# A change to a kernel

A Trainium2 kernel in raw Bass. Each change is traced through the code before it is run; then its result is given, and at the end why.

## The inputs

From the reference program:

~~~python
kernel_name = 'mk_prb_d2_jaxref_r8_587b2d'
~~~

The reference program's inputs, by name, type and shape:

~~~text
L0_attn_query: float32 [4, 1024, 128]
L0_attn_key: float32 [4, 256, 128]
L0_attn_value: float32 [4, 256, 128]
L0_attn_in_proj_weight: float32 [384, 128]
L0_attn_out_proj_weight: float32 [128, 128]
L0_ffn_w_gate: float32 [352, 128]
L0_ffn_w_up: float32 [352, 128]
L0_ffn_w_down: float32 [128, 352]
L1_attn_Wq: float32 [128, 128]
L1_attn_Wk: float32 [128, 128]
L1_attn_Wv: float32 [128, 128]
L1_attn_Wo: float32 [128, 128]
L1_attn_bo: float32 [128]
L1_attn_Wconv: float32 [128, 128, 3]
L1_ffn_gate_w: float32 [128, 8]
L1_ffn_bias: float32 [8]
L1_ffn_up_w: float32 [8, 128, 512]
L1_ffn_up_b: float32 [8, 512]
L1_ffn_down_w: float32 [8, 512, 128]
L1_ffn_down_b: float32 [8, 128]
L1_ffn_sw_up: float32 [128, 512]
L1_ffn_sb_up: float32 [512]
L1_ffn_sw_down: float32 [512, 128]
L1_ffn_sb_down: float32 [128]
~~~

## The kernel

This version passes the check below. Parts that the changes do not touch are left out, as marked.

~~~python
from contextlib import ExitStack
import concourse.bass as bass
from concourse import mybir
ALU = mybir.AluOpType
ACT = mybir.ActivationFunctionType
F32 = mybir.dt.float32
BF16 = mybir.dt.bfloat16
F32R = mybir.dt.float32r
I32 = mybir.dt.int32
U32 = mybir.dt.uint32
AX = mybir.AxisListType
P = 128
B, T, E = 4, 1024, 128
H, D = 16, 8
TILES = B * T // P
CHUNK = 512
CHUNKS = B * T // CHUNK
CT = CHUNK // P
# ... lines 19 to 22 left out
EXPERTS, HID = 8, 512
HT = HID // P
# ... lines 25 to 35 left out
START = 1
# ... lines 37 to 42 left out
COUNTS = {
# ... lines 44 to 47 left out
    "ffn": """
        operand_cleared gate_up_done silu_done hidden_steps magic_done hq_ready hq_turned hqt_copied down_done y_added""",
    "attention": """
        banks_filled banks_read split_steps maxima_stored scores_t_ready
        exp_done unseen_zeroed pv_done v_staged o_copied inverse_done""",
    "between": """
        o_staged o_turned ot_copied projected x_added stats_done moment_steps root_steps xn_ready
        xn_turned xnt_copied rows_kept xnt_saved q_projected q_copied split_steps q_stored logits_done conv_done
        conv_copied k_projected k_copied v_projected v_copied k_stored router_steps sigmoid_done
        conv_split""",
    "plan": """
# ... lines 59 to 65 stand in the diff
SLOT_TILES = (B * T * TOPK - EXPERTS) // CHUNK + EXPERTS
SLOTS = SLOT_TILES * CHUNK
ROW = E + 2
NOWHERE = 1 << 24
HALF = HT * P
BLOCK = 4 * HALF
CUTS = 2 * (EXPERTS + 1)
BATCH_CUTS = CUTS // (B - 1)
BATCH_SENDS = TOPK * TILES // B
SENDS_EACH = BATCH_SENDS // GROUPS
WR, XR, YR = 4, 6, 4
EARLY = 2
# ... lines 78 to 83 left out
def fp4_scales(eng, x, amax, scale, inverse, step, base, scale_free=None):
    eng.tensor_reduce(amax, x, AX.X, ALU.max, apply_absolute_value=True).then_inc(step, 1)
    eng.wait_ge(step, base + 1)
    if scale_free is not None:
        eng.wait_ge(*scale_free)
    eng.tensor_scalar(scale, amax, 1.0 / 6.0, 1e-12, ALU.mult, ALU.max).then_inc(step, 1)
# ... lines 90 to 92 left out
    eng.tensor_scalar(inverse, amax, 1.0 - 2.0 ** -23, None, ALU.mult).then_inc(step, 1)
    eng.wait_ge(step, base + 4)
def fp4_round(eng, x, v, m, inverse, step, base):
    wide = [x.shape[0], x.shape[1], FPB]
    eng.tensor_tensor(v, x, inverse.unsqueeze(2).broadcast_to(wide), ALU.mult).then_inc(step, 1)
# ... lines 98 to 100 left out
    eng.tensor_scalar(m, m, 1.0, MAGIC, ALU.max, ALU.mult).then_inc(step, 1)
    eng.wait_ge(step, base + 3)
    eng.tensor_tensor(v, v, m, ALU.add).then_inc(step, 1)
# ... lines 104 to 107 left out
def moments(dve, stats, mean, var, tmp, step, base):
    n_half = P // 2
    dve.tensor_tensor(mean, stats[:, :, 1], stats[:, :, 4], ALU.add).then_inc(step, 1)
    dve.tensor_tensor(tmp, stats[:, :, 1], stats[:, :, 4], ALU.subtract).then_inc(step, 1)
    dve.tensor_tensor(var, stats[:, :, 2], stats[:, :, 5], ALU.add).then_inc(step, 1)
    dve.wait_ge(step, base + 3)
    dve.tensor_scalar(mean, mean, 0.5, None, ALU.mult).then_inc(step, 1)
    dve.scalar_tensor_tensor(tmp, tmp, 0.25, tmp, ALU.mult, ALU.mult).then_inc(step, 1)
    dve.wait_ge(step, base + 5)
    dve.scalar_tensor_tensor(var, var, 1.0 / (2 * n_half), tmp, ALU.mult, ALU.add).then_inc(step, 1)
def split_parts(pool, x, rest, parts, step, base, passed):
    pool.tensor_scalar(parts[:, 0, :], x, 1.0, 0.0, ALU.mult, ALU.add).then_inc(step, 1)
# ... lines 120 to 122 left out
    pool.tensor_scalar(parts[:, 1, :], rest, 1.0, 0.0, ALU.mult, ALU.add).then_inc(step, 1)
# ... lines 124 to 154 left out
def first_projection(nc, io, sb, dram):
    with ExitStack() as ctx:
        def tmp(name, shape, dt=F32):
            return ctx.enter_context(nc.sbuf_tensor(name, shape, dt))
        def sem(name):
            return ctx.enter_context(nc.semaphore(name))
        def bank(name):
            return ctx.enter_context(nc.psum_tensor(name, [P, 512], F32))
# ... lines 163 to 166 left out
        NB = CHUNK // FPB
        xn = [tmp(f"n_xn{i}", [P, CHUNK]) for i in range(2)]
        xv, xm, xq = (tmp(n, [P, CHUNK]) for n in ("n_v", "n_m", "n_xq"))
        am, sc, inv = (tmp(n, [P, NB]) for n in ("n_am", "n_sc", "n_inv"))
# ... lines 171 to 182 left out
        BT = T // P
        s = sb["counts"]["project"]
        blocks = lambda a: a[:, :].rearrange("p (a b) -> p a b", b=FPB)
        X = sb["x"]
        block = ctx.enter_context(nc.Block())
        @block.sync
        def _(sp):
            x_view = io["x"].rearrange("b (g p) e -> p (b g) e", p=P)
            for b in range(B):
                tiles = slice(b * T // P, (b + 1) * T // P)
                sp.dma_start(X[:, tiles, :], x_view[:, tiles, :]).then_inc(x_in[b], 16)
                if b == 0:
                    sp.dma_start(sb["wqkv"][:, :], io["wqkv"]).then_inc(qkv_in, 16)
# ... lines 196 to 206 left out
        def _(pool):
            def root(b):
                tiles = slice(b * BT, (b + 1) * BT)
                pool.wait_ge(moment_steps, 6 * (b + 1))
                pool.tensor_scalar(var[:, tiles], var[:, tiles], 1.0, EPS, ALU.mult, ALU.add).then_inc(root_steps, 1)
# ... lines 212 to 238 left out
            pool.iota(sb["iota8i"][:, :], [[1, EXPERTS]], base=0, channel_multiplier=0).then_inc(built, 1)
            pool.iota(sb["home"][:, :, :], [[B * T, TOPK], [P, TILES]], base=0, channel_multiplier=1).then_inc(built, 1)
            pool.iota(sb["firsts_i"][:, :], [[CHUNK, SLOT_TILES]], base=0, channel_multiplier=0).then_inc(built, 1)
# ... lines 242 to 252 left out
            pool.memset(sb["empty_row"][:, E:E + 1].bitcast(I32), NOWHERE).then_inc(shaped, 1)
            pool.affine_select(out=sb["earlier"][:, :], in_=sb["earlier"][:, :], compare_op=ALU.is_ge, fill=0.0,
                               base=-1, pattern=[[1, P]], channel_multiplier=-1).then_inc(shaped, 1)
            pool.affine_select(out=sb["upto"][:, :, :], in_=sb["upto"][:, :, :], compare_op=ALU.is_ge, fill=0.0,
                               base=0, pattern=[[1, EXPERTS], [-1, EXPERTS]], channel_multiplier=0).then_inc(shaped, 1)
# ... lines 258 to 261 left out
        def _(dve):
            def statistics(b):
                tiles = slice(b * BT, (b + 1) * BT)
                dve.wait_ge(x_in[b], 16)
                for g in range(b * BT, (b + 1) * BT):
                    dve.bn_stats(stats[:, g, :], X[:, g, :]).then_inc(stats_done, 1)
                dve.wait_ge(stats_done, (b + 1) * BT)
                moments(dve, stats[:, tiles, :], sb["mean"][:, tiles], var[:, tiles], mtmp[:, tiles], moment_steps, 6 * b)
            def normalise(n):
# ... lines 271 to 275 left out
                for t in range(CT):
                    g = n * CT + t
                    dve.tensor_scalar(xn[n % 2][:, t * P:(t + 1) * P], X[:, g, :], sb["mean"][:, g:g + 1],
                                      sb["rstd"][:, g:g + 1], ALU.subtract, ALU.mult).then_inc(s["xn_ready"], 1)
            dve.memset(flat, 0.0).then_inc(w_zero, 1)
            def weights():
# ... lines 282 to 305 left out
        def _(pe):
# ... lines 307 to 320 left out
            def project(n):
# ... lines 322 to 324 left out
                for i, done in enumerate(("q_projected", "k_projected")):
                    pe.matmul(p_qk[n % 2][i][:, :], sb["wqkv"][:, i * E:(i + 1) * E], xnt[:, :],
                              start=True, stop=True, skip_group_check=True).then_inc(s[done], 1)
# ... lines 328 to 334 left out
            def take_off(n, part, copied):
                for i in range(2):
                    pe.wait_ge(s[copied], 2 * n + i + 1)
                    pe.matmul(p_qk[n % 2][i][:, :], sb["minus_identb"][:, :], parts[n % 2][i][:, part, :],
                              start=False, stop=True, skip_group_check=True).then_inc(s["rests_done"], 1)
            def turn_weights():
                pe.wait_ge(w_step, 10)
                pe.wait_ge(s["v_copied"], CHUNKS)
# ... lines 343 to 372 left out
        def _(act):
# ... lines 374 to 412 left out
            act.dma_start(flat[:, 6 * P:6 * P + INNER], io["w_down"]).then_inc(w_in, 16)
# ... lines 414 to 427 left out
def quantised_ffn(nc, sb, dram):
    with ExitStack() as ctx:
        def tmp(name, shape, dt=F32):
            return ctx.enter_context(nc.sbuf_tensor(name, shape, dt))
        def bank(name):
            return ctx.enter_context(nc.psum_tensor(name, [P, 512], F32))
        NB = INNER // FPB
# ... lines 435 to 439 left out
        am, inv = (tmp(n, [P, 2 * NB]) for n in ("f_am", "f_inv"))
# ... lines 441 to 455 left out
        def _(sp):
            store_qk(sp, sb, dram, CHUNKS - 1, 1)
            for par in range(2):
                sp.wait_ge(sb["counts"]["project"][f"q_stored{par}"], STORES * CHUNKS // 2)
                sp.wait_ge(sb["counts"]["project"][f"k_stored{par}"], STORES * CHUNKS // 2)
# ... lines 461 to 477 left out
        def _(pe):
# ... lines 479 to 496 left out
            def down(i):
# ... lines 498 to 508 left out
                last.then_inc(s["down_done"], 1)
# ... lines 510 to 518 left out
        def _(act):
# ... lines 520 to 526 left out
            def copy(i):
                if i >= 2:
                    act.wait_ge(s["down_done"], START + i - 1)
# ... lines 530 to 543 left out
            def add(i):
                act.wait_ge(s["down_done"], START + i + 1)
# ... lines 546 to 560 left out
        def _(dve):
            step = s["hidden_steps"]
            wide = [P, 2 * NB, FPB]
            def scale(i):
                if i:
                    dve.wait_ge(step, scaled(i - 1, QUOTIENT))
                for u in range(2):
                    dve.wait_ge(s["silu_done"], START + 2 * i + u + 1)
                    dve.tensor_tensor(flat(h)[:, u * INNER:(u + 1) * INNER], act_gate[:, u * INNER:(u + 1) * INNER],
                                      p_up[u][:, 0:INNER], ALU.mult).then_inc(step, 1)
# ... lines 571 to 577 left out
                dve.tensor_tensor(v, h[:, :, :], inv[:, :].unsqueeze(2).broadcast_to(wide), ALU.mult).then_inc(step, 1)
                dve.wait_ge(step, scaled(i, QUOTIENT))
                dve.tensor_scalar(m.bitcast(I32), v.bitcast(I32), EXPONENT, None, ALU.bitwise_and).then_inc(step, 1)
            def quantise(i):
                v, m = flat(hv[i % 2]), flat(hm[i % 2])
                dve.wait_ge(s["magic_done"], START + i + 1)
                dve.scalar_tensor_tensor(v, m, MAGIC, v, ALU.add, ALU.add).then_inc(step, 1)
                dve.wait_ge(step, rounded(i, ROUNDED))
                dve.scalar_tensor_tensor(v, v, -MAGIC, m, ALU.add, ALU.subtract).then_inc(step, 1)
# ... lines 587 to 591 left out
class Geometry:
    def __init__(self, layer):
        self.layer = layer
# ... lines 595 to 624 left out
    def order(self):
# ... lines 626 to 640 left out
        turns, outs, emptied, sums_free, before = [], [], [], 0, None
        while sums < units * S or outs:
            n, k, half = pairs // (2 * S), pairs // 2 % S, pairs % 2
            at = n + steps_share[k]
# ... lines 645 to 689 left out
            if what == "pair":
# ... lines 691 to 696 left out
                order.append(("pair", n, k, half))
# ... lines 698 to 700 left out
            if what == "weigh":
                pe = start + weigh_pe[sums % S]
                sums_end[sums] = pe + 2 * PASS_US
                m, st = sums // S, self.steps[sums % S]
                order.append(("weigh", m, sums % S, 0))
                if st["last"]:
                    act = sums_free = copied_end[m, st["c"]] = max(act, sums_end[sums]) + 4 * REDUCE_US
                    order.append(("end", m, st["c"], 0))
                    outs.append((m, st["c"]))
                sums += 1
            before = what
        return order
def counted_before(layer):
    geo = Geometry(0)
    units = B * GROUPS
    ends = T // CHUNK * units
    uses = sum(what in BANK_USES for what, *_ in geo.order())
    layer0 = dict(banks_filled=uses, banks_read=uses, split_steps=units * geo.split, maxima_stored=16 * units, scores_t_ready=2 * units * geo.S,
# ... lines 719 to 724 stand in the diff
    v_all = sb[f"v{layer}"]
    mask_s = [sb["mask_s0"][:, :]] if layer == 0 else [sb["mask_s1"][:, r, :] for r in range(STRIDE)]
    with ExitStack() as ctx:
        def tmp(name, shape, dt=F32):
            return ctx.enter_context(nc.sbuf_tensor(f"a{layer}_{name}", shape, dt))
        def sem(name):
            return ctx.enter_context(nc.semaphore(f"a{layer}_{name}"))
# ... lines 732 to 739 left out
        p_s = [ctx.enter_context(nc.psum_tensor(f"a{layer}_ps{i}", [P, 512], F32)) for i in range(BANKS)]
        p_st = [ctx.enter_context(nc.psum_tensor(f"a{layer}_pst{i}", [P, 2, 512], F32)) for i in range(2)]
        p_o = ctx.enter_context(nc.psum_tensor(f"a{layer}_po", [P, 512], F32))
        s, since = sb["counts"]["attention"], counted_before(layer)
        e = sb["counts"]["experts"]
        if layer == 0:
            raw = [tmp(f"raw{i}", [P, HALF]) for i in range(2)]
# ... lines 747 to 757 left out
        def cut_store(sp, b, i):
            sp.wait_ge(e["cut_done"], START + 2 * (BATCH_CUTS * b + i + 1))
            where = dram["weights"][b * BATCH_CUTS + i, :, :]
            sp.dma_start(where, parts[i % 2][:, :, :].rearrange("p a h -> p (a h)").bitcast(F32)).then_inc(e[f"cut_stored{i % 2}"], 16)
        def cut(pool, b, i):
            at = BATCH_CUTS * b + i
            wait_apart(pool, sb["raw_in"][i % 2], 16 * (BATCH_CUTS // 2 * b + i // 2 + 1), sb["passed"])
            wait_apart(pool, e[f"cut_stored{i % 2}"], START + 16 * (BATCH_CUTS // 2 * b + i // 2), sb["passed"])
            pool.tensor_scalar(parts[i % 2][:, 0, :], raw[i % 2][:, :], 1.0, 0.0, ALU.mult, ALU.add)\
                .then_inc(e["cut_done"], 1)
            pool.wait_ge(e["cut_done"], START + 2 * at + 1)
# ... lines 769 to 771 left out
        def _(sp):
            if layer == 1:
                store_q1(sp, sb, dram, B - 1, 1)
                store_k1(sp, sb, dram, B - 1)
                sp.wait_ge(sb["counts"]["between"]["q_stored"], START + STORES * CHUNKS)
                sp.wait_ge(sb["counts"]["between"]["k_stored"], START + STORES * B)
            use = 0
            for what, n, k, part in order:
                if what == "end" and layer == 0 and n < (B - 1) * GROUPS:
# ... lines 781 to 784 left out
                        if i < BATCH_CUTS and ends != 1:
                            raw_load(sp, b, i)
                if what == "turn_max":
                    sp.wait_ge(s["banks_read"], read(use))
                    sp.dma_start(sb["qp"][n % GROUPS][KROWS:KROWS + PARTS, :, :].rearrange("r j t -> r (j t)"),
                                 top_rows[:, :]).then_inc(s["maxima_stored"], 16)
                if what == "next_load":
# ... lines 792 to 797 stand in the diff
                kt, full = geo.key_tiles, geo.keys // P
                f0 = n % GROUPS * GH * D
                v0 = n // GROUPS * kt
                dst = sb["vh"][n % 2]
                last = pool.tensor_copy(dst[:, 0:full, :, 0:D],
                                        v_all[:, v0:v0 + full, f0:f0 + GH * D]
                                        .rearrange("p k (j d) -> p k j d", d=D))
# ... lines 805 to 811 left out
            def zero_unseen(n, k, half):
# ... lines 813 to 816 left out
                pool.affine_select(out=seen, in_=seen, compare_op=ALU.is_ge, fill=0.0, base=m0,
                                   pattern=[[0, 2], [1, mw]], channel_multiplier=-1 if layer == 0 else -STRIDE)\
                    .then_inc(s["unseen_zeroed"], 1)
            def send_row(at):
                choice, t = at // TILES, at % TILES
                if t == 0:
                    pool.wait_ge(sb["later_in"], 16 * (sb["later_loads"] + 4))
                    if choice:
                        pool.wait_ge(sb["rows_sent"], 16 * TILES * choice)
# ... lines 826 to 845 left out
        def _(pe):
# ... lines 847 to 850 left out
            def fill(n, k, use):
                f, slot = geo.fills[k], n % GROUPS
                if k == 0:
                    pe.wait_ge(sb["loaded"][slot], 16 * LOADS * (layer * B + n // GROUPS + 1))
# ... lines 855 to 878 left out
            def pair(n, k, half):
# ... lines 880 to 892 left out
            def weigh(n, k):
# ... lines 894 to 899 left out
                if st["mask"]:
                    pe.wait_ge(s["unseen_zeroed"], since["unseen_zeroed"] + 2 * (M * n + geo.masked.index(k) + 1))
                for j in range(GH):
                    last = pe.matmul(p_o[VW * j:VW * (j + 1), st["off"]:CHUNK], sb["vh"][n % 2][0:st["rows"], st["kt"], j, :],
                                     probs[local % RING][0:st["rows"], j, st["off"]:CHUNK],
                                     start=st["first"], stop=st["last"], tile_position=(0, VW * j),
                                     skip_group_check=True)
# ... lines 907 to 942 left out
        def _(dve):
# ... lines 944 to 946 left out
            def fill(n, k, use):
# ... lines 948 to 952 left out
                dve.tensor_reduce(out, scores, AX.X, ALU.max).then_inc(s["banks_read"], 1)
            def tail(n, use):
                base = geo.split * n
                top = tops[n % 2]
# ... lines 957 to 965 left out
                dve.scalar_tensor_tensor(top_rest[:, :, :], top[:, :, :], -1.0, top_parts[:, 0, :, :],
                                         ALU.mult, ALU.subtract).then_inc(s["split_steps"], 1)
# ... lines 968 to 1006 left out
def set_rows(pool, sb, choice):
    p = sb["counts"]["plan"]
    pool.tensor_copy(sb["rows"][:, :, E:E + 1].bitcast(I32), sb["home"][:, choice, :].unsqueeze(2)).then_inc(p["rows_set"], 1)
    pool.tensor_copy(sb["rows"][:, :, E + 1:E + 2], sb["gates"][:, :, choice].unsqueeze(2)).then_inc(p["rows_set"], 1)
    pool.wait_ge(p["rows_set"], START + 2 * choice + 2)
def between_layers(nc, sb, dram):
    BT = T // P
    KT = -(-KEYS1 // P)
    with ExitStack() as ctx:
        def tmp(name, shape, dt=F32):
            return ctx.enter_context(nc.sbuf_tensor("b_" + name, shape, dt))
        def bank(name):
            return ctx.enter_context(nc.psum_tensor("b_" + name, [P, 512], F32))
# ... lines 1020 to 1026 left out
        top, where = tmp("top", [P, BT, 8]), tmp("where", [P, BT, 8], U32)
# ... lines 1028 to 1030 left out
        upto, ends, base = tmp("upto", [P, EXPERTS, EXPERTS]), tmp("ends", [P, EXPERTS]), tmp("base", [P, EXPERTS])
# ... lines 1032 to 1034 left out
        p_t, p_y, p_xn, p_q, p_r, p_c, p_k, p_v = (bank(n) for n in "pt py pxn pq pr pc pk pv".split())
# ... lines 1036 to 1038 left out
        X = sb["x"]
# ... lines 1040 to 1051 left out
        def _(pool):
            def root(n):
                wait_apart(pool, s["moment_steps"], START + 6 * (n + 1), sb["passed"])
                pool.tensor_scalar(var[:, :], var[:, :], 1.0, EPS, ALU.mult, ALU.add).then_inc(s["root_steps"], 1)
# ... lines 1056 to 1089 left out
        def _(pe):
            def turn_o(n):
                pe.wait_ge(s["o_staged"], START + n + 1)
                pe.wait_ge(s["ot_copied"], START + n)
                for t in range(CT):
                    last = pe.transpose(p_t[:, t * P:(t + 1) * P], o_st[:, t * P:(t + 1) * P], sb["ident"][:, :])
                last.then_inc(s["o_turned"], 1)
            def project(n):
                pe.wait_ge(s["ot_copied"], START + n + 1)
                pe.wait_ge(s["x_added"], START + n)
# ... lines 1100 to 1102 left out
                last.then_inc(s["projected"], 1)
# ... lines 1104 to 1139 left out
            def rank():
                groups = (TILES + 1) * EXPERTS
                pe.wait_ge(s["router_steps"], START + RS * B)
                pe.wait_ge(s["x_added"], START + CHUNKS)
# ... lines 1144 to 1156 left out
        def _(act):
            def copy_o(n):
                act.wait_ge(s["o_turned"], START + n + 1)
                act.wait_ge(s["projected"], START + n)
                act.activation(o_t[:, :], p_t[:, :], ACT.Copy).then_inc(s["ot_copied"], 1)
# ... lines 1162 to 1197 left out
        def _(dve):
            def stage_o(n):
                dve.wait_ge(s["o_turned"], START + n)
# ... lines 1201 to 1204 left out
                dve.tensor_copy(sb["big"][:, bass.ds(n * CHUNK, CHUNK)],
                                xnt[:, c * CHUNK:(c + 1) * CHUNK]).then_inc(s["xnt_saved"], 1)
            def normalise(n, beside):
                tiles = bass.ds(n * CT, CT)
                dve.wait_ge(s["projected"], START + n + 1)
                dve.tensor_tensor(X[:, tiles, :], X[:, tiles, :], p_y[:, :].rearrange("p (t e) -> p t e", e=E), ALU.add)\
                    .then_inc(s["x_added"], 1)
                wait_apart(dve, s["x_added"], START + n + 1, sb["passed"])
# ... lines 1213 to 1236 left out
            def batch(b):
# ... lines 1238 to 1243 left out
                for t in range(BT):
                    dve.max(top[:, t, :], sig[:, t, :]).then_inc(step, 1)
                wait_apart(dve, step, START + base + 1 + BT, sb["passed"])
                for t in range(BT):
                    dve.max_index(where[:, t, :], top[:, t, :], sig[:, t, :]).then_inc(step, 1)
                at = base + 1 + 2 * BT
                dve.wait_ge(step, START + at)
                dve.tensor_copy(where_f[:, :, :], where[:, :, 0:2]).then_inc(step, 1)
                dve.tensor_tensor(den[:, :], top[:, :, 0], top[:, :, 1], ALU.add).then_inc(step, 1)
                dve.wait_ge(step, START + at + 2)
                wide = [P, BT, EXPERTS]
                iota = sb["iota8"][:, :].unsqueeze(1).broadcast_to(wide)
                tiles = bass.ds(b * BT, BT)
# ... lines 1257 to 1259 left out
                dve.tensor_scalar(den[:, :], den[:, :], 1e-6, None, ALU.add).then_inc(step, 1)
                wait_apart(dve, step, START + at + 5, sb["passed"])
                dve.reciprocal(den[:, :], den[:, :]).then_inc(step, 1)
                dve.tensor_tensor(sb["hot_sum"][:, tiles, :], hot, hot2, ALU.add).then_inc(step, 1)
                dve.wait_ge(step, START + at + 7)
                dve.tensor_tensor(sb["gates"][:, tiles, :], top[:, :, 0:TOPK],
                                  den[:, :].unsqueeze(2).broadcast_to([P, BT, TOPK]), ALU.mult).then_inc(step, 1)
            def place_tokens():
# ... lines 1268 to 1272 left out
                dve.tensor_scalar(counted[:, :], totals, float(CHUNK - 1), None, ALU.add).then_inc(step, 1)
# ... lines 1274 to 1278 left out
                dve.tensor_tensor(upto[:, :, :], sb["upto"][:, :, :],
                                  spread[:, :].unsqueeze(1).broadcast_to([P, EXPERTS, EXPERTS]), ALU.mult).then_inc(step, 1)
                dve.wait_ge(step, START + 4)
                dve.tensor_reduce(ends[:, :], upto[:, :, :], AX.X, ALU.add).then_inc(step, 1)
# ... lines 1283 to 1290 left out
                dve.tensor_reduce(expert_f[:, :], passed_by[:, :, :], AX.X, ALU.add).then_inc(step, 1)
                dve.wait_ge(step, START + 9)
                for i in range(TOPK):
                    dve.tensor_tensor(chosen[:, i, :, :], sb["hot"][:, i, :, :], place[:, :, :], ALU.mult).then_inc(step, 1)
                dve.tensor_scalar(sb["expert_of"][:, :], expert_f[:, :], float(EXPERTS - 1), None, ALU.min).then_inc(step, 1)
                dve.wait_ge(step, START + 12)
                dve.tensor_reduce(slot_f[:, :, :], chosen[:, :, :, :], AX.X, ALU.add).then_inc(step, 1)
                dve.wait_ge(step, START + 13)
                dve.tensor_copy(sb["slots"][:, :, :], slot_f[:, :, :]).then_inc(step, 1)
            dve.memset(sb["hot_sum"][:, TILES:TILES + 1, :], 0.0)
# ... lines 1301 to 1304 left out
def experts(nc, sb, dram, io, out):
    JOBS = CHUNKS + SLOT_TILES
    UPS = JOBS * HT
    BEHIND = 3
    with ExitStack() as ctx:
        def tmp(name, shape, dt=F32):
            return ctx.enter_context(nc.sbuf_tensor("e_" + name, shape, dt))
        def bank(name):
            return ctx.enter_context(nc.psum_tensor("e_" + name, [P, 512], F32))
        UR, RR, HR = 2, 3, 4
        x_parts = [[tmp(f"x{part}{i}", [P, CHUNK], F32R) for part in "ht"] for i in range(2)]
# ... lines 1316 to 1342 stand in the diff
            return j - EARLY if EARLY <= j < EARLY + SLOT_TILES else None
        def shared_chunk(j):
            if slot_tile(j) is not None or j >= JOBS:
                return None
            return j if j < EARLY else j - SLOT_TILES
        def shared_job(n):
            return n if n < EARLY else n + SLOT_TILES
        def weights(j):
            r = slot_tile(j)
            return shared_w if r is None else slot_w[r % WR]
        def biases(j):
            r = slot_tile(j)
            return shared_b if r is None else slot_b[r % WR]
        def run(step):
            for m in range(HT * (JOBS + 1) + 1):
                step(m, m // HT, m % HT)
        @block.sync
        def _(sp):
            def load_weights(r):
                if r >= WR:
                    sp.wait_ge(s["down_done"], START + HT * (EARLY + r - WR + 1))
                    sp.wait_ge(s["sums_read"], START + EARLY + r - WR + 1)
                expert = sp.value_load(sb["expert_of"][0:1, r:r + 1], min_val=0, max_val=EXPERTS - 1)
                sp.dma_start(slot_w[r % WR][:, :, :].rearrange("p (c a) h -> p c (a h)", a=2).bitcast(F32),
                             dram["weights"][bass.ds(2 * expert, 2), :, :].rearrange("c p h -> p c h"))\
                    .then_inc(slot_w_in[r % WR], 16)
                sp.dma_start(slot_b[r % WR][:, :], io["wbias"][bass.ds(expert, 1), :, :].rearrange("c p h -> (c p) h"))\
                    .then_inc(slot_w_in[r % WR], 16)
            def load_rows(r):
                if r >= XR:
                    sp.wait_ge(y_sent[(r - XR) % YR], 16 * CT * ((r - XR) // YR + 1))
# ... lines 1374 to 1385 stand in the diff
                load_rows(r)
            for r in range(1, WR):
                load_weights(r)
            for r in range(SLOT_TILES):
                if r + WR < SLOT_TILES:
                    load_weights(r + WR)
                if XR <= r + XR - 1 < SLOT_TILES:
# ... lines 1393 to 1407 stand in the diff
        def _(pool):
            def add_bias(n):
                xc = X[:, n * CT:(n + 1) * CT, :]
                pool.tensor_tensor(xc, xc, sb["bo"][:, :].unsqueeze(1).broadcast_to([P, CT, E]), ALU.add)\
                    .then_inc(s["bias_added"], 1)
            def send_sums(r):
                pool.wait_ge(s["rows_done"], START + EARLY + r + 1)
                for t in range(CT):
                    pool.indirect_dma_start(dram["chosen"],
                                            bass.IndirectOffsetOnAxis(slot_x[r % XR][:, t, E:E + 1].bitcast(U32), 0),
                                            slot_y[r % YR][:, t, :], None, bounds_check=TOPK * B * T - 1,
                                            oob_is_err=False).then_inc(y_sent[r % YR], 16)
            for n in range(CHUNKS):
# ... lines 1421 to 1435 stand in the diff
                pe.matmul(out_, w_h, m_head, start=start, stop=False, skip_group_check=True)
                pe.matmul(out_, w_t_, m_head, start=False, stop=False, skip_group_check=True)
                return pe.matmul(out_, w_h, m_tail, start=False, stop=stop, skip_group_check=True)
            def up(m, j, h):
                if h == 0:
                    if j == 0:
                        pe.wait_ge(shared_in[0], 2 * 16)
                    r = slot_tile(j)
                    if r is not None:
                        pe.wait_ge(slot_w_in[r % WR], 32 * (r // WR + 1))
                    pe.wait_ge(s["x_tail"], START + j + 1)
                if m >= UR:
                    pe.wait_ge(s["gelu_done"], START + m - UR + 1)
                cols = slice(h * P, (h + 1) * P)
                w = weights(j)
                three_passes(p_up[m % UR][:, :], w[:, 0, cols], w[:, 1, cols], x_parts[j % 2][0][:, :],
                             x_parts[j % 2][1][:, :]).then_inc(s["up_done"], 1)
            def down(m, j, h):
                if m == 0:
                    pe.wait_ge(shared_in[1], 16)
                if h == 0 and j >= 2:
                    pe.wait_ge(s["sums_read"], START + j - 1)
                pe.wait_ge(s["tails_done"], START + m + 1)
                rows = slice(h * P, (h + 1) * P)
                w = weights(j)
                three_passes(p_dn[j % 2][:, :], w[:, 2, rows], w[:, 3, rows], heads[m % HR][:, :], tails[m % HR][:, :],
                             start=h == 0, stop=h == HT - 1).then_inc(s["down_done"], 1)
            def turn_x(j):
                r = slot_tile(j)
                pe.wait_ge(slot_x_in[r % XR], 16 * (r // XR + 1))
                pe.wait_ge(s["x_tail"], START + j)
                for t in range(CT):
                    last = pe.transpose(p_x[:, t * P:(t + 1) * P], slot_x[r % XR][:, t, 0:E], sb["ident"][:, :])
                last.then_inc(s["x_turned"], 1)
            def turn_y(j):
                pe.wait_ge(s["sums_read"], START + j + 1)
                pe.wait_ge(s["rows_done"], START + j)
# ... lines 1473 to 1478 stand in the diff
                    last = pe.transpose(p_t[:, t * P:(t + 1) * P], sb["o"][:, n * CT + t, :], sb["ident"][:, :])
                last.then_inc(s["o_turned"], 1)
            def project(n):
                pe.wait_ge(s["ot_copied"], START + n + 1)
                pe.wait_ge(s["x_added"], START + n)
                for t in range(CT):
                    last = pe.matmul(p_a[:, t * P:(t + 1) * P], o_t[:, t * P:(t + 1) * P], sb["wo1"][:, :],
                                     start=True, stop=True)
                last.then_inc(s["projected"], 1)
            def step(m, j, k):
                if j < JOBS:
                    up(m, j, k)
                if BEHIND <= m < UPS + BEHIND:
# ... lines 1492 to 1504 stand in the diff
                act.wait_ge(s["up_done"], START + m + 1)
                if m >= RR:
                    act.wait_ge(s["tails_done"], START + m - RR + 1)
                act.activation(hidden[m % RR][:, :], p_up[m % UR][:, :], ACT.Gelu, bias=biases(j)[:, k:k + 1])\
                    .then_inc(s["gelu_done"], 1)
                if k % 2 == 0:
                    act.wait_ge(s["gelu_done"], START + m + 1)
                    if m >= HR:
                        act.wait_ge(s["down_done"], START + m - HR + 1)
                    act.activation(heads[m % HR][:, :], hidden[m % RR][:, :], ACT.Copy).then_inc(s["heads_act"], 1)
            def split_x(j):
                act.wait_ge(s["x_turned"], START + slot_tile(j) + 1)
                act.wait_ge(s["up_done"], START + HT * (j - 1))
                act.activation(x_parts[j % 2][0][:, :], p_x[:, :], ACT.Copy).then_inc(s["x_head"], 1)
            def read_sums(j):
                act.wait_ge(s["down_done"], START + HT * (j + 1))
                if j >= 2:
                    act.wait_ge(s["y_turned"], START + j - 1)
                act.activation(sums[j % 2][:, :], p_dn[j % 2][:, :], ACT.Identity, bias=biases(j)[:, HT:HT + 1])\
                    .then_inc(s["sums_read"], 1)
            def keep_rows(j):
                n = shared_chunk(j)
                act.wait_ge(s["y_turned"], START + j + 1)
                if j:
                    act.wait_ge(s["rows_done"], START + j)
                act.activation(acc[:, n * CT:(n + 1) * CT, :], p_y[:, :].rearrange("p (t e) -> p t e", e=E), ACT.Copy)\
                    .then_inc(s["rows_done"], 1)
            def step(m, j, k):
                if k == 3 and 0 < j <= JOBS:
                    read_sums(j - 1)
                if j < JOBS:
                    tile(m, j, k)
                if k == 1 and j < CHUNKS:
# ... lines 1538 to 1544 stand in the diff
            run(step)
        @block.vector
        def _(dve):
            def stage_x(j):
                n = shared_chunk(j)
                whole = sb["big"][:, n * CHUNK:(n + 1) * CHUNK]
                if j >= 2:
                    dve.wait_ge(s["up_done"], START + HT * (j - 1))
                dve.tensor_copy(x_parts[j % 2][0][:, :], whole).then_inc(s["x_head"], 1)
                dve.wait_ge(s["x_head"], START + j + 1)
                dve.tensor_tensor(x_parts[j % 2][1][:, :], whole, x_parts[j % 2][0][:, :].bitcast(F32), ALU.subtract)\
                    .then_inc(s["x_tail"], 1)
            def rest_x(j):
                dve.wait_ge(s["x_head"], START + j + 1)
                dve.tensor_tensor(x_parts[j % 2][1][:, :], p_x[:, :], x_parts[j % 2][0][:, :].bitcast(F32), ALU.subtract)\
                    .then_inc(s["x_tail"], 1)
            def tail(m, j, k):
# ... lines 1562 to 1565 left out
                if m >= HR:
                    dve.wait_ge(s["down_done"], START + m - HR + 1)
# ... lines 1568 to 1572 left out
            def keep_rows(j):
                turned = p_y[:, :].rearrange("p (t e) -> p t e", e=E)
                dve.wait_ge(s["y_turned"], START + j + 1)
                r = slot_tile(j)
                if j:
                    dve.wait_ge(s["rows_done"], START + j)
                if r >= YR:
                    dve.wait_ge(y_sent[r % YR], 16 * CT * (r // YR))
                gate = slot_x[r % XR][:, :, E + 1:E + 2].broadcast_to([P, CT, E])
                dve.tensor_tensor(slot_y[r % YR][:, :, :], turned, gate, ALU.mult).then_inc(s["rows_done"], 1)
            def add_projected(n):
                xc = X[:, n * CT:(n + 1) * CT, :]
# ... lines 1585 to 1607 stand in the diff
                if k == 3 and j < CHUNKS:
                    add_projected(j)
                if k == 1 and shared_chunk(j + 1) is not None:
                    stage_x(j + 1)
                if k == 0 and j >= 2 and slot_tile(j - 2) is not None:
                    keep_rows(j - 2)
# ... lines 1614 to 1624 stand in the diff
        def keep(name, shape, dt=F32):
            sb[name] = ctx.enter_context(nc.sbuf_tensor(name, shape, dt))
        keep("x", [P, TILES, E])
        keep("big", [P, B * T])
        keep("o", [P, TILES, E])
        for name, n in (("wqkv", 3 * E), ("wout", E), ("wq1", E), ("wk1", E), ("wv1", E), ("wo1", E), ("bo", E),
                        ("gw", EXPERTS), ("gbias", EXPERTS), ("wg", INNER), ("wu", INNER), ("minus_half", TILES), ("minus_magic", 1),
                        ("ident", P), ("iota8", EXPERTS)):
            keep(name, [P, n])
        keep("mean", [P, TILES])
        keep("rstd", [P, TILES])
        keep("wconv", [P, STRIDE, E])
        keep("wd", [P, 3, P])
        keep("iota8i", [P, EXPERTS], I32)
        keep("identb", [P, P], BF16)
        keep("minus_identb", [P, P], BF16)
        keep("mask_s0", [P, P], BF16)
        keep("mask_s1", [P, STRIDE, P // STRIDE + 2], BF16)
        keep("rows", [P, TILES, ROW])
        keep("home", [P, TOPK, TILES], I32)
        keep("hot", [P, TOPK, TILES, EXPERTS])
        keep("hot_sum", [P, TILES + 1, EXPERTS], BF16)
        keep("gates", [P, TILES, TOPK])
        keep("slots", [P, TOPK, TILES], U32)
        keep("expert_of", [P, SLOT_TILES], I32)
        keep("firsts", [P, SLOT_TILES])
        keep("firsts_i", [P, SLOT_TILES], I32)
        keep("earlier", [P, P], BF16)
# ... lines 1653 to 1658 stand in the diff
                                        ("out", 2))}
        sb["rows_sent"] = ctx.enter_context(nc.semaphore("rows_sent"))
        sb["counts"] = {stage: {n: ctx.enter_context(nc.semaphore(f"{stage}_{n}")) for n in names.split()}
                        for stage, names in COUNTS.items()}
        sb["loaded"] = [ctx.enter_context(nc.semaphore(f"loaded{g}")) for g in range(GROUPS)]
        sb["passed"] = ctx.enter_context(nc.semaphore("passed"))
        sb["later_in"] = ctx.enter_context(nc.semaphore("later_in"))
        dram = {f"{name}{layer}": nc.dram_tensor(f"{name}{layer}_parts", [2 * GROUPS, rows, D, 2, B * n], BF16,
                                                 kind="Internal").ap()
                for name, rows, layer, n in (("q", PARTS, 0, T), ("k", PARTS, 0, T),
                                             ("q", PARTS, 1, T), ("k", PARTS, 1, KEYS1))}
        dram["weights"] = nc.dram_tensor("weight_parts", [CUTS, P, 2 * HALF], F32, kind="Internal").ap()
        dram["slots"] = nc.dram_tensor("slot_rows", [SLOTS, ROW], F32, kind="Internal").ap()
        dram["chosen"] = nc.dram_tensor("chosen_rows", [TOPK * B * T, E], F32, kind="Internal").ap()
        with ExitStack() as attentions:
            sb["v0"] = sb["rows"]
            sb["v1"] = attentions.enter_context(nc.sbuf_tensor("v1", [P, B * -(-KEYS1 // P), E], F32))
# ... lines 1676 to 1687 left out
def kernel(**inputs):
# ... lines 1689 to 1712 left out
    io = {k: nc.dram_tensor("in_" + k, v.shape, mybir.dt.from_np(v.dtype), kind="ExternalInput").ap()
# ... lines 1714 to 1718 left out
~~~

## The check

Each version is built for the chip and then run in the instruction-level simulator with its race detector on. The run must end, and the outputs must be finite and agree with the reference within bounds. A version can fail by a data race, a semaphore race, a deadlock, NaN or inf, wrong values, a read of memory that it has not written, or a refusal by the build. The simulator fills memory that was never written with NaN and refuses most reads of bytes that still belong to an earlier tile.

## Change 1, to the kernel above

~~~diff
--- before.py
+++ after.py
@@ -59,7 +59,7 @@
         ranked plan_steps rows_set""",
     "experts": """
         cut_done cut_stored0 cut_stored1 x_head x_tail x_turned up_done gelu_done heads_act heads_dve tails_done
-        down_done sums_read y_turned rows_done pairs_added totals_added bias_added o_turned ot_copied projected
+        down_done sums_read y_turned rows_done totals_added bias_added o_turned ot_copied projected
         x_added res_steps res_ready""",
 }
 TOPK = 2
@@ -719,6 +719,14 @@
                   exp_done=2 * units * geo.S, unseen_zeroed=2 * units * len(geo.masked), pv_done=units * geo.S,
                   v_staged=units, o_copied=ends, inverse_done=ends)
     return {name: START + layer * count for name, count in layer0.items()}
+def load_shared(sp, io, sb, dram):
+    for i in range(2):
+        sp.wait_ge(sb["counts"]["experts"][f"cut_stored{i}"], START + 16 * CUTS // 2)
+    shared_in = sb["landed"]["shared"]
+    sp.dma_start(sb["shared_b"][:, :], io["wbias"][EXPERTS, :, :]).then_inc(shared_in[0], 16)
+    for c in range(2):
+        sp.dma_start(sb["shared_w"][:, 2 * c:2 * c + 2, :].rearrange("p a h -> p (a h)").bitcast(F32),
+                     dram["weights"][2 * EXPERTS + c, :, :]).then_inc(shared_in[c], 16)
 def attention(nc, io, sb, dram, layer):
     geo = Geometry(layer)
     F, S, M = geo.F, geo.S, len(geo.masked)
@@ -792,6 +800,8 @@
                     sp.wait_ge(s["scores_t_ready"], since["scores_t_ready"] + 2 * S * (n + 1))
                     load_operands(sp, sb, dram, layer, geo.keys, n // GROUPS + 1, n % GROUPS)
                 use += what in BANK_USES
+            if layer == 1:
+                load_shared(sp, io, sb, dram)
         @block.gpsimd
         def _(pool):
             def stage(n):
@@ -1316,27 +1326,32 @@
         hidden = [tmp(f"hidden{i}", [P, CHUNK]) for i in range(RR)]
         heads = [tmp(f"heads{i}", [P, CHUNK], F32R) for i in range(HR)]
         tails = [tmp(f"tails{i}", [P, CHUNK], F32R) for i in range(HR)]
-        shared_w, shared_b = tmp("shared_w", [P, 4, HALF], F32R), tmp("shared_b", [P, HT + 1])
+        shared_w, shared_b = sb["shared_w"], sb["shared_b"]
         slot_w = [tmp(f"slot_w{i}", [P, 4, HALF], F32R) for i in range(WR)]
         slot_b = [tmp(f"slot_b{i}", [P, HT + 1]) for i in range(WR)]
         slot_x = [tmp(f"slot_x{i}", [P, CT, ROW]) for i in range(XR)]
         slot_y = [tmp(f"slot_y{i}", [P, CT, E]) for i in range(YR)]
         sums = [tmp(f"sums{i}", [P, CHUNK]) for i in range(2)]
-        acc = tmp("acc", [P, TILES, E])
+        acc = tmp("acc", [P, EARLY * CT, E])
         o_t = tmp("o_t", [P, CHUNK])
-        res = [tmp(f"res{i}", [P, CT, P]) for i in range(2)]
-        top, inv = tmp("top", [P, CT]), tmp("inv", [P, CT])
+        top, inv = tmp("top", [P, 2 * CT]), tmp("inv", [P, 2 * CT])
         p_up = [bank(f"pup{i}") for i in range(UR)]
         p_dn = [bank(f"pdn{i}") for i in range(2)]
         p_x, p_t, p_a, p_y = bank("px"), bank("pt"), bank("pa"), bank("py")
+        p_total = [p_t, p_a, p_x, p_y]
         shared_in, slot_w_in, slot_x_in, y_sent, chosen_in, out_stored = (sb["landed"][n] for n in (
             "shared", "slot_w", "slot_x", "sent", "chosen", "out"))
         s = sb["counts"]["experts"]
-        RES = 4
-        FINISH_AT = [HT * (JOBS - 2 + i // 2) + 2 * (i % 2) + 1 for i in range(4)]
-        LATE_FINISHED = len(FINISH_AT)
+        FINAL = [2, 3, 0, 4, 1, 5, 6, 7]
+        RES = 5
+        FINISH_AT = {HT * (JOBS - 1) + 1: 0, HT * JOBS: 1}
+        TURN_AT = {HT * (EARLY + n + SLOT_TILES + 2): EARLY + n for n in range(3)}
+        TURN_AT.update({HT * JOBS: 5, HT * JOBS + 2: 6, HT * (JOBS + 1): 7})
+        ADD_AT = {HT * (JOBS - 2) + 1: 0, HT * (JOBS - 2) + 3: 1, HT * (JOBS - 1) + 1: 2, HT * (JOBS - 1) + 3: 3,
+                  HT * JOBS + 1: 4}
         X = sb["x"]
         picked = [sb["rows"][:, :, 0:E], sb["o"][:, :, :]]
+        res = sb["big"][:, :].rearrange("p (g e) -> p g e", e=E)
         out_view = out.rearrange("b (g p) e -> p (b g) e", p=P)
         block = ctx.enter_context(nc.Block())
         def slot_tile(j):
@@ -1374,12 +1389,6 @@
                 sp.dma_start(slot_x[r % XR][:, :, :],
                              dram["slots"][r * CHUNK:(r + 1) * CHUNK, :].rearrange("(t p) c -> p t c", p=P))\
                     .then_inc(slot_x_in[r % XR], 16)
-            for i in range(2):
-                sp.wait_ge(s[f"cut_stored{i}"], START + 16 * CUTS // 2)
-            sp.dma_start(shared_b[:, :], io["wbias"][EXPERTS, :, :]).then_inc(shared_in[0], 16)
-            for c in range(2):
-                sp.dma_start(shared_w[:, 2 * c:2 * c + 2, :].rearrange("p a h -> p (a h)").bitcast(F32),
-                             dram["weights"][2 * EXPERTS + c, :, :]).then_inc(shared_in[c], 16)
             sp.wait_ge(sb["rows_sent"], 16 * TOPK * TILES)
             load_weights(0)
             for r in range(XR):
@@ -1393,15 +1402,16 @@
                     load_rows(r + XR - 1)
             for i in range(YR):
                 sp.wait_ge(y_sent[i], 16 * CT * len(range(i, SLOT_TILES, YR)))
-            for n in range(CHUNKS):
+            for at, n in enumerate(FINAL):
                 for i in range(TOPK):
                     first = i * B * T + n * CHUNK
                     sp.dma_start(picked[i][:, n * CT:(n + 1) * CT, :],
                                  dram["chosen"][first:first + CHUNK, :].rearrange("(t p) e -> p t e", p=P))\
-                        .then_inc(chosen_in[n // 2], 16)
-            for n in range(CHUNKS):
-                sp.wait_ge(s["res_ready"], START + CT * (n + 1))
-                sp.dma_start(out_view[:, n * CT:(n + 1) * CT, :], res[n % 2][:, :, :]).then_inc(out_stored[n % 2], 16)
+                        .then_inc(chosen_in[at // 2], 16)
+            for at, n in enumerate(FINAL):
+                sp.wait_ge(s["res_ready"], START + CT * (at + 1))
+                tiles = slice(n * CT, (n + 1) * CT)
+                sp.dma_start(out_view[:, tiles, :], res[:, tiles, :]).then_inc(out_stored[at % 2], 16)
             for i in range(2):
                 sp.wait_ge(out_stored[i], 16 * CHUNKS // 2)
         @block.gpsimd
@@ -1421,15 +1431,6 @@
                 add_bias(n)
             for r in range(SLOT_TILES):
                 send_sums(r)
-            for n in range(CHUNKS):
-                pool.wait_ge(chosen_in[n // 2], 2 * 16 * TOPK)
-                tiles = slice(n * CT, (n + 1) * CT)
-                pool.tensor_tensor(picked[0][:, tiles, :], picked[0][:, tiles, :], picked[1][:, tiles, :], ALU.add)\
-                    .then_inc(s["pairs_added"], 1)
-                pool.wait_ge(s["pairs_added"], START + n + 1)
-                pool.wait_ge(s["rows_done"], START + shared_job(n) + 1)
-                pool.tensor_tensor(acc[:, tiles, :], acc[:, tiles, :], picked[0][:, tiles, :], ALU.add)\
-                    .then_inc(s["totals_added"], 1)
         @block.tensor
         def _(pe):
             def three_passes(out_, w_h, w_t_, m_head, m_tail, stop=True, start=True):
@@ -1473,6 +1474,40 @@
                 for t in range(CT):
                     last = pe.transpose(p_y[:, t * P:(t + 1) * P], sums[j % 2][:, t * P:(t + 1) * P], sb["ident"][:, :])
                 last.then_inc(s["y_turned"], 1)
+            def turn_total(n):
+                at, j = FINAL.index(n), shared_job(n)
+                pe.wait_ge(s["sums_read"], START + j + 1)
+                bank_free(at)
+                for t in range(CT):
+                    last = pe.matmul(p_total[at % 4][:, t * P:(t + 1) * P], sums[j % 2][:, t * P:(t + 1) * P],
+                                     sb["ident"][:, :], start=t == 0, stop=False, is_transpose=True,
+                                     skip_group_check=True)
+                last.then_inc(s["y_turned"], 1)
+            def bank_free(at):
+                if at == 0:
+                    pe.wait_ge(s["ot_copied"], START + CHUNKS)
+                elif at == 1:
+                    pe.wait_ge(s["x_added"], START + CHUNKS)
+                elif at == 2:
+                    pe.wait_ge(s["x_tail"], START + EARLY + SLOT_TILES)
+                elif at == 3:
+                    pe.wait_ge(s["rows_done"], START + EARLY + SLOT_TILES)
+                else:
+                    pe.wait_ge(s["res_ready"], START + CT * (at - 3))
+            def add_rows(at):
+                n = FINAL[at]
+                tiles = slice(n * CT, (n + 1) * CT)
+                whole = p_total[at % 4][:, :].rearrange("p (t e) -> p t e", e=E)
+                if n < EARLY:
+                    bank_free(at)
+                    pe.wait_ge(s["rows_done"], START + n + 1)
+                    pe.matmul(whole, sb["ident"][:, :], acc[:, tiles, :], start=True, stop=False, skip_group_check=True)
+                if at % 2 == 0:
+                    pe.wait_ge(chosen_in[at // 2], 2 * 16 * TOPK)
+                for i in range(TOPK):
+                    last = pe.matmul(whole, sb["ident"][:, :], picked[i][:, tiles, :], start=False, stop=i == TOPK - 1,
+                                     skip_group_check=True)
+                last.then_inc(s["totals_added"], 1)
             def turn_o(n):
                 pe.wait_ge(s["ot_copied"], START + n)
                 for t in range(CT):
@@ -1492,13 +1527,19 @@
                     down(m - BEHIND, (m - BEHIND) // HT, (m - BEHIND) % HT)
                 if k == 0 and j < CHUNKS:
                     turn_o(j)
-                if k == 0 and j >= 2:
+                if k == 0 and 2 <= j < 2 + EARLY + SLOT_TILES:
                     turn_y(j - 2)
+                if m in TURN_AT:
+                    turn_total(TURN_AT[m])
+                if m in ADD_AT:
+                    add_rows(ADD_AT[m])
                 if k == 0 and slot_tile(j + 1) is not None:
                     turn_x(j + 1)
                 if k == 2 and j < CHUNKS:
                     project(j)
             run(step)
+            for at in range(len(ADD_AT), CHUNKS):
+                add_rows(at)
         @block.scalar
         def _(act):
             def tile(m, j, k):
@@ -1538,7 +1579,7 @@
                     act.wait_ge(s["o_turned"], START + j + 1)
                     act.wait_ge(s["projected"], START + j)
                     act.activation(o_t[:, :], p_t[:, :], ACT.Copy).then_inc(s["ot_copied"], 1)
-                if k == 0 and j >= 2 and shared_chunk(j - 2) is not None:
+                if k == 0 and 2 <= j < 2 + EARLY:
                     keep_rows(j - 2)
                 if k == 0 and slot_tile(j + 1) is not None:
                     split_x(j + 1)
@@ -1585,23 +1626,25 @@
                 dve.wait_ge(s["projected"], START + n + 1)
                 dve.wait_ge(s["bias_added"], START + n + 1)
                 dve.tensor_tensor(xc, xc, p_a[:, :].rearrange("p (t e) -> p t e", e=E), ALU.add).then_inc(s["x_added"], 1)
-            def finish(n):
-                step, base = s["res_steps"], RES * n
-                total = acc[:, n * CT:(n + 1) * CT, :]
-                dve.wait_ge(s["totals_added"], START + n + 1)
-                dve.tensor_reduce(top[:, :], total, AX.X, ALU.max, apply_absolute_value=True).then_inc(step, 1)
-                dve.wait_ge(step, START + base + 1)
+            def finish(pair):
+                step, base = s["res_steps"], RES * pair
+                total = [p_total[at % 4][:, :].rearrange("p (t e) -> p t e", e=E) for at in (2 * pair, 2 * pair + 1)]
+                for i in range(2):
+                    dve.wait_ge(s["totals_added"], START + 2 * pair + i + 1)
+                    dve.tensor_reduce(top[:, i * CT:(i + 1) * CT], total[i], AX.X, ALU.max, apply_absolute_value=True)\
+                        .then_inc(step, 1)
+                dve.wait_ge(step, START + base + 2)
                 dve.tensor_scalar(top[:, :], top[:, :], 0.1, 1e-6, ALU.mult, ALU.add).then_inc(step, 1)
-                dve.wait_ge(step, START + base + 2)
+                dve.wait_ge(step, START + base + 3)
                 dve.reciprocal(inv[:, :], top[:, :]).then_inc(step, 1)
-                dve.wait_ge(step, START + base + 3)
+                dve.wait_ge(step, START + base + 4)
                 dve.tensor_scalar(inv[:, :], inv[:, :], 0.1, None, ALU.mult).then_inc(step, 1)
-                dve.wait_ge(step, START + base + 4)
-                if n >= 2:
-                    dve.wait_ge(out_stored[n % 2], 16 * (n // 2))
-                for t in range(CT):
-                    dve.scalar_tensor_tensor(res[n % 2][:, t, :], acc[:, n * CT + t, :], inv[:, t:t + 1],
-                                             X[:, n * CT + t, :], ALU.mult, ALU.add).then_inc(s["res_ready"], 1)
+                dve.wait_ge(step, START + base + 5)
+                for i in range(2):
+                    n = FINAL[2 * pair + i]
+                    for t in range(CT):
+                        dve.scalar_tensor_tensor(res[:, n * CT + t, :], total[i][:, t, :], inv[:, i * CT + t:i * CT + t + 1],
+                                                 X[:, n * CT + t, :], ALU.mult, ALU.add).then_inc(s["res_ready"], 1)
             def step(m, j, k):
                 if j < JOBS:
                     tail(m, j, k)
@@ -1614,11 +1657,11 @@
                 if k == 0 and slot_tile(j + 1) is not None:
                     rest_x(j + 1)
                 if m in FINISH_AT:
-                    finish(FINISH_AT.index(m))
+                    finish(FINISH_AT[m])
             stage_x(0)
             run(step)
-            for n in range(LATE_FINISHED, CHUNKS):
-                finish(n)
+            for pair in range(len(FINISH_AT), CHUNKS // 2):
+                finish(pair)
 def build(nc, io, out):
     with ExitStack() as ctx:
         sb = {}
@@ -1653,6 +1696,8 @@
         keep("ones", [P, P], BF16)
         keep("upto", [P, EXPERTS, EXPERTS])
         keep("empty_row", [P, ROW])
+        keep("shared_w", [P, 4, HALF], F32R)
+        keep("shared_b", [P, HT + 1])
         sb["raw_in"] = [ctx.enter_context(nc.semaphore(f"raw_in{i}")) for i in range(2)]
         sb["landed"] = {name: [ctx.enter_context(nc.semaphore(f"{name}_landed{i}")) for i in range(n)]
                         for name, n in (("shared", 2), ("slot_w", WR), ("slot_x", XR), ("sent", YR), ("chosen", CHUNKS // 2),
~~~

### Trace

1. Hunks in order.
- `COUNTS` loses `pairs_added`.
- New `load_shared` waits on `cut_stored{0,1}` and sends three DMAs into kept `shared_w`/`shared_b`, on `shared_in`. Layer 1 attention's SP calls it last.
- `experts`: `acc` shrinks to 8 tiles, `res` becomes a view of `big`, `top`/`inv` double, and `p_total` reuses `p_t, p_a, p_x, p_y`. `FINAL`, `RES = 5`, `FINISH_AT`, `TURN_AT` and `ADD_AT` schedule the work.
- SP drops the shared loads; chosen loads and output stores follow `FINAL`.
- Pool drops its two adds per chunk.
- PE gains `turn_total`, `bank_free` and `add_rows`; `turn_y` stops after job 24.
- ACT `keep_rows` is limited to jobs 0 and 1.
- DVE `finish` works on pairs in PSUM.
- `build` keeps `shared_w`, `shared_b`.

2. Constants: TILES=32, CHUNKS=8, CT=4, SLOT_TILES=(8192-8)//512+8=23, JOBS=31, HT=4; `run` covers m=0..128. Shared jobs are 0, 1, 25..30. TURN_AT={108:2,112:3,116:4,124:5,126:6,128:7}. ADD_AT={117:0,119:1,121:2,123:3,125:4}; adds 5..7 follow the run. FINISH_AT={121:pair 0,124:pair 1}.

3. Shared weights: who writes them before the first read? `load_shared` waits START+144 on each cut semaphore, nine stores of 16 for CUTS=18. Cuts come from layer 0 (`what == "end" and layer == 0`), three batches of 6. `shared_in[0]` receives 16+16 and PE waits 32; `shared_in[1]` receives 16 and PE waits 16. ACT reads `shared_b` only after `up_done`, which follows PE's wait. The removed SP waits also protected `load_weights` reads of `dram["weights"]`; they now sit earlier on the same SP queue. The buffers are kept for the whole build, so no scope ends under an in-flight DMA.

4. Space: `shared_w` is 4\*512\*4=8192 B per partition plus 20 B, now live in every stage. In `experts` `acc` falls from 16384 to 4096 B and `res` drops 4096 B. In the other stages about 8 KiB is added; those allocations are partly left out, so no total can be formed.

5. `y_turned` order. `turn_y` covers jobs 0..24, the last at m=104. `turn_total` then covers jobs 25, 26, 27, 28, 29, 30 at m=108..128, still one increment per job in order. ACT `read_sums(j)` waits START+j-1. For j=27 at m=115, job 25 was turned at m=108. For j=30 at m=127, job 28 was turned at m=124. `sums[0]` is therefore free.

6. Can PE and ACT wait on each other? Turn 5 at m=124 needs `sums_read` of job 28, produced at ACT m=119 after down 115 (PE m=118). Turn 6 at m=126 needs job 29, read at m=123 after down 119 (PE m=122). Turn 7 at m=128 needs job 30, read at m=127 after down 123, which PE issues at m=126 before turn 6. No cycle.

7. Banks at first use. at=0 takes `p_t` after eight `ot_copied`; at=1 `p_a` after eight `x_added`; at=2 `p_x` after `x_tail` of job 24, whose last `turn_x` was m=92. at=3 takes `p_y` after `rows_done` START+25, reached by DVE at m=104. No later instruction of the old kind touches these banks.

8. Bank reuse. at=4 (m=125) waits `res_ready` 4, at=5 (m=124) waits 8, both from pair 0 at DVE m=121. That pair needs adds 0 and 1, at PE m=117 and 119. at=6 (m=126) and at=7 (m=128) wait 12 and 16, from pair 1 at DVE m=124, which needs adds 2 and 3 at m=121 and 123. Every producer precedes its waiter. The count also covers the earlier reduction of each bank, so PE never writes a bank DVE still reads.

9. Does `start=t == 0` spoil the total? The Trainium skill's PSUM page says `first_mm` clears bits for the whole bank, and a flagless write overwrites where the bit is clear and adds where it is set. Transposes t=1..3 overwrite disjoint 128-column groups. The page reports that an fp32 transpose does set its bits, the exception being narrower outputs. The two picked matmuls then add to all 512 columns. Chunks 0 and 1 begin with `start=True` on `acc`. Between turn and add, the same bank receives nothing: turn 5 uses `p_a`, add 4 uses `p_t`.

10. Operands: identity times `picked` keeps token partitions, and the transpose gives tokens by E, the same layout. All operands are fp32 and each output is one 2 KiB bank. `picked[0]` has row stride 130, a legal three-dimensional pattern. DVE's `scalar_tensor_tensor` has one PSUM tensor, `total`; X and `inv` are in SBUF.

11. Chosen rows: each `chosen_in[at // 2]` gets 4 DMAs, 64 in all; PE waits 64 at even `at`, and the odd one follows on the same queue. The loads wait for all `y_sent`, which needs `rows_done` up to job 24, reached before PE blocks at m=117.

12. `acc`: tiles 0..7 for chunks 0 and 1. `keep_rows` runs at j=2 and 3 only, and PE waits `rows_done` START+n+1. In bounds.

13. `res` over `big`: is `big` still read? The last `stage_x(30)` is at m=117. DVE's tail work at m=120 depends on PE's up 120, which waits `x_tail` START+31, so that reading is finished before m=121. The view is 32 by 128, all 4096 columns. Each chunk is stored after `res_ready` START+4(at+1), and `out_stored` gets 64 each.

14. `finish` steps: 2 reductions, scale, reciprocal, scale make 5, matching waits base+2..+5. Could pair 3's reciprocal overwrite `inv` while pair 2 reads it? It waits for that pair's later reductions and scale, and the PSUM page calls VectorE's queue strict FIFO; their completion covers the earlier reads.

15. Weighing: counts, banks and order close. The riskiest new access is the PSUM accumulation onto a transposed group in a reused bank, closed by `pe.wait_ge(s["res_ready"], START + CT * (at - 3))` and the fp32 transpose's written bits. The unresolved remainder is the 8 KiB held through attention, and the builder's view of a non-starting transpose. The forecast is a pass.

Verdict before the run: it passes the check (chance of passing: 80 in 100).

### Result

The version passed the check. It also gave the right result on a Trainium2 chip.

## Why change 1 passed

A near version deadlocked:

~~~text
DeadlockException: Deadlock detected!
simulate(): machine quiescent with 5 timeline(s) still parked — deadlock:
  Core 0: PE waits for ACT, ACT waits for PE.
  The program has branches, so an instruction said to be still to come may never run.
  Core 0: PE is stuck at I-18102 (EventSemaphore, just before kernel.py:1482): experts_sums_read (Sem207) is 25 and must be >= 27. ACT I-19008 (Activation, kernel.py:1563) would add 1, but comes 7 instructions after I-18998, where ACT is stuck; 6 more instructions would add to it.
[cut]
~~~

From that version to this one:

~~~diff
--- before.py
+++ after.py
@@ -1346,5 +1346,5 @@
         RES = 5
         FINISH_AT = {HT * (JOBS - 1) + 1: 0, HT * JOBS: 1}
-        TURN_AT = {HT * (EARLY + n + SLOT_TILES): EARLY + n for n in range(3)}
+        TURN_AT = {HT * (EARLY + n + SLOT_TILES + 2): EARLY + n for n in range(3)}
         TURN_AT.update({HT * JOBS: 5, HT * JOBS + 2: 6, HT * (JOBS + 1): 7})
         ADD_AT = {HT * (JOBS - 2) + 1: 0, HT * (JOBS - 2) + 3: 1, HT * (JOBS - 1) + 1: 2, HT * (JOBS - 1) + 3: 3,
@@ -1480,6 +1480,7 @@
                 bank_free(at)
                 for t in range(CT):
-                    last = pe.transpose(p_total[at % 4][:, t * P:(t + 1) * P], sums[j % 2][:, t * P:(t + 1) * P],
-                                        sb["ident"][:, :])
+                    last = pe.matmul(p_total[at % 4][:, t * P:(t + 1) * P], sums[j % 2][:, t * P:(t + 1) * P],
+                                     sb["ident"][:, :], start=t == 0, stop=False, is_transpose=True,
+                                     skip_group_check=True)
                 last.then_inc(s["y_turned"], 1)
             def bank_free(at):
~~~

The easiest place to break is the first `turn_total`. PE waits there for `sums_read` to reach START+j+1, and that count depends on PE's own matmuls.

For chunk 2 the job is 25, so the threshold is 27. `read_sums(25)` runs on ACT at m=107 and waits for 104 down tiles. PE issues tile 103 at m=106, because `down` runs BEHIND=3. In this version `HT * (EARLY + n + SLOT_TILES + 2)` gives 108, 112 and 116. All tiles and reads needed by jobs 25, 26 and 27 come earlier (PE m=106, 110, 114; ACT m=107, 111, 115).

The near version lacked the `+ 2`, giving 100, 104 and 108. At m=100 PE had issued down tiles only through 97 and ACT had read jobs 0 to 23. That is the message's 25, against 27 required. The next addition was job 24's read, with 6 more after it: the 7 reads of jobs 24 to 30 still to come, of which the wait needed two. ACT was likely parked in `tile` at m=101 on `up_done`, which PE could no longer raise.

The rule comes from the code: an engine's wait must stand after every instruction on its own queue that the awaited increment needs. The message confirms the cycle.

The trace in hindsight. The forecast was right. Step 6 carries the decisive method, placing each read against the down tile that feeds it, but applies it only to turns 5, 6 and 7. Turns 2, 3 and 4 at m=108, 112 and 116, the first of which is where the near version hung (at its m=100), are listed in step 2 and never tested against `sums_read`; step 5 tests only ACT's waits on `y_turned`. Step 4 left the space in the other stages open because of left-out lines, and step 15 left open the builder's view of a non-starting transpose. The passing build settles both for this kernel, and the correct chip result supports the accumulation in step 9.

To carry over. When a software-pipelined schedule moves a wait to a numbered trip, compute for each scheduled entry, the first included, the trip at which the same engine issues the last instruction that the awaited increment depends on.
